# A change to a kernel

A Trainium2 kernel in raw Bass. Each change is traced through the code before it is run; then its result is given, and at the end why.

## The kernel

This version passes the check below. Parts that the changes do not touch are left out, as marked.

~~~python
import concourse.bass as bass
from concourse import mybir
from contextlib import ExitStack
def conv_stack_kernel(nc, x, conv_wT, conv_cT, conv_b, qkv_blocks, qk_bias, v_bias, gram_wT, gamma,
                      gate_wT, w13T, w2T, identity, ones, group_ones, edge_mask, expert_rank,
                      before, tables,
                      out):
    fp32, bf16 = mybir.dt.float32, mybir.dt.bfloat16
    ALU, ACT, AX = mybir.AluOpType, mybir.ActivationFunctionType, mybir.AxisListType.X
    AXY = mybir.AxisListType.XY
    B, C, SIDE = x.shape[0], x.shape[1], x.shape[2]
    N = SIDE * SIDE
    P = 128
    H = C // P
    T = B * N
    TILES = T // P
    CH = 512
    NCH = T // CH
    BPC = CH // N
    GROUP = 8
    K = 5
    NK = K * K
    REACH = (K // 2) * (SIDE + 1)
    WIN = 2 * REACH + 1
    ROW = P + 2 * REACH
    HEADS, D = 32, C // 32
    PARTS = 3
    KR = PARTS * PARTS * D
    HPG = 4
    NG = HEADS // HPG
    UPG = HPG * 4
    UNITS = NG * UPG
# ... lines 33 to 38 left out
    E = gate_wT.shape[1]
    TOP = 2
    PAIRS = TOP * TILES
    SLOTS = (TOP * T + E * (P - 1)) // P
    YROWS = T + P
# ... lines 44 to 46 left out
    EPS_NORM2 = 1e-24
    gram_dram = nc.dram_tensor("gram_rows", (TILES, P, ROW), fp32, kind="Internal").ap()
    part_dram = nc.dram_tensor("qk_parts", (2, C, PARTS, T), bf16, kind="Internal").ap()
    row_dram = nc.dram_tensor("token_rows", (YROWS, C + E), fp32, kind="Internal").ap()
    y_dram = nc.dram_tensor("pair_rows", (TOP * T + SLOTS * P, C), fp32, kind="Internal").ap()
    ctx = ExitStack()
    with ctx:
# ... lines 54 to 57 left out
        def view(t, off, dims, rows=P):
# ... lines 59 to 61 left out
            return bass.AP(t, off, [[width, rows]] + [list(d) for d in dims])
        x_res = sb("x_res", [P, H, T])
        x_hat = sb("x_hat", [P, H, T])
        work = sb("work", [P, H * T])
        e_ring = sb("e_ring", [P, ER, UW])
        scratch = sb("scratch", [P, 6144])
        q_stack = sb("q_stack", [KR, HPG, T], bf16)
        k_stack = sb("k_stack", [KR, HPG, T], bf16)
        v_slot = sb("v_slot", [P, B * H, HPG, HPG * D])
        w13_sb = sb("w13_sb", [P, H, E * 2 * C])
        w2_sb = sb("w2_sb", [P, H, E * C])
        conv_wT_sb = sb("conv_wT_sb", [P, H, C])
        conv_cT_sb = sb("conv_cT_sb", [NK, C])
# ... lines 75 to 83 left out
        ones_sb = sb("ones_sb", [P, P])
# ... lines 85 to 96 left out
        SPC = H * BPC
        stats = sb("stats", [P, NCH, SPC, 6])
        gn = sb("gn", [P, NCH, 4, SPC])
        gn_tmp = sb("gn_tmp", [P, NCH, SPC])
# ... lines 101 to 108 stand in the diff
        cor_t = view(e_ring, 0, [[1, T]], rows=NK)
        o_sb = scratch[:, 0:CH]
        parts = [buf.bitcast(bf16).rearrange("p (s a t) -> p s a t", s=2, a=PARTS)
                 for buf in (e_ring[:, 2:8, :].rearrange("p a b -> p (a b)"), scratch[:, :])]
        s_sum = x_hat[:, 0, 0:2 * P].rearrange("p (s n) -> p s n", s=2)
        s_ln = x_hat[:, 0, 2 * P:4 * P].rearrange("p (s n) -> p s n", s=2)
        s_inv = x_hat[:, 0, CH:CH + RS * P].rearrange("p (s n) -> p s n", s=RS)
# ... lines 116 to 119 left out
        rows = work[:, :].rearrange("p (t c) -> p t c", t=TILES)
# ... lines 121 to 128 left out
        gated = view(scratch, 4096, [[C, 2], [1, C]])
        gated_t = view(scratch, 4096 + 2 * C, [[C, 2], [1, C]])
        y_rows = view(scratch, 4096 + 4 * C, [[C, 4], [1, C]])
        y_back = [buf.rearrange("p (t c) -> p t c", t=TILES) for buf in (work[:, :], x_hat[:, :].rearrange("p h t -> p (h t)"))]
        COL = 11 * TILES * E
        POS, HI, LO = (COL + 128 + i * PAIRS for i in range(3))
# ... lines 135 to 141 left out
        AWAY = OWN_GATE + E
        RANK = 32
        HUGE = 3.0e38
        v_all = work[:, :].rearrange("p (t c) -> p t c", t=TILES)
# ... lines 146 to 152 stand in the diff
        def bank(i):
            return ps[:, i, :]
        def s_view(off, *dims):
            return view(scratch, off, dims)
        x_in = [sem(f"x_in{c}") for c in range(NCH)]
        first_in, conv_in, consts_in, w_in = sem("first_in"), sem("conv_in"), sem("consts_in"), sem("w_in")
        pool_init = sem("pool_init")
        gn_sums = [sem(f"gn_sums{k}") for k in range(4)]
        gn_group, gn_var, gn_rstd, gn_coef = (sem("gn_" + n) for n in ("group", "var", "rstd", "coef"))
        xhat_act, xhat_dve = sem("xhat_act"), sem("xhat_dve")
        dve_chain, act_chain = sem("dve_chain"), sem("act_chain")
        sq_done, n2_done, n2_floor, rn_done, fn_done = (sem(n) for n in ("sq_done", "n2_done", "n2_floor", "rn_done", "fn_done"))
        gram_done, gram_row = sem("gram_done"), sem("gram_row")
        gram_out = [sem(f"gram_out{c}") for c in range(NCH)]
        band_in = [sem(f"band_in{c}") for c in range(NCH)]
        parts_out = [sem(f"parts_out{n}") for n in range(2 * H)]
        cor_done, cor_tr, cor_t_done, y_done, relu_done, x1_done = (
            sem(n) for n in ("cor_done", "cor_tr", "cor_t_done", "y_done", "relu_done", "x1_done"))
        qk_done, part1, rest_done, part2, part3 = (
            sem(n) for n in ("qk_done", "part1", "rest_done", "part2", "part3"))
        v_done, v_stored = sem("v_done"), sem("v_stored")
        stack_in = [sem(f"stack_in{i}") for i in range(HPG)]
# ... lines 175 to 177 left out
        v_slot_ready = [sem(f"v_slot_ready{i}") for i in range(HPG)]
# ... lines 179 to 197 left out
        def slot_steps(eng, step):
# ... lines 199 to 201 left out
            with eng.Fori(0, (SLOTS - 7) // XR) as i:
# ... lines 203 to 206 left out
        def attention_steps(eng, step):
# ... lines 208 to 211 left out
            for u in range(LAG):
                step(UNITS + u, UNITS + u, u, NG, lambda k: k > u)
# ... lines 214 to 217 left out
        assert (SLOTS - 7) % XR == 0 and UPG % ER == 0
# ... lines 219 to 221 left out
        def _(sp):
            for c in range(NCH):
                for h in range(H):
                    sp.dma_start(x_res[:, h, c * CH:(c + 1) * CH].rearrange("p (b n) -> p b n", b=BPC),
                                 x[c * BPC:(c + 1) * BPC, h * P:(h + 1) * P].rearrange("b p y x -> p b (y x)")
                                 ).then_inc(x_in[c], 16)
                if c == 0:
                    for dst, src in ((conv_wT_sb[:], conv_wT.rearrange("h p o -> p h o")), (mask_sb[:], edge_mask),
                                     (conv_cT_sb[:], conv_cT), (conv_b_sb[:], conv_b)):
                        sp.dma_start(dst, src).then_inc(conv_in, 16)
# ... lines 232 to 235 left out
            for dst, src in later:
                sp.dma_start(dst, src).then_inc(consts_in, 16)
            sp.wait_ge(pool_init, 2)
            zeros = v_slot[:, :].rearrange("p a h d -> p (a h d)")
            sp.dma_start(row_dram[T:YROWS], zeros[:, 0:C + E]).then_inc(zero_out, 16)
            for c in range(NCH):
                sp.wait_ge(gram_row, TPC * (c + 1))
                sp.dma_start(gram_dram[c * TPC:(c + 1) * TPC].rearrange("t p r -> p t r"),
                             view(scratch, GST + (c % 2) * TPC * ROW, [[ROW, TPC], [1, ROW]])
                             ).then_inc(gram_out[c], 16)
                sp.wait_ge(gram_out[c], 16)
# ... lines 247 to 252 stand in the diff
                             ).then_inc(stack_in[i], 16)
# ... lines 254 to 281 stand in the diff
                             rows[:, c * TPC:(c + 1) * TPC]).then_inc(row_out, 16)
            sp.wait_ge(comb_done, 1)
            sp.dma_start(row_dram[0:T, C:C + E].rearrange("(t p) e -> p t e", p=P),
                         s_view(7 * TILES * E, [E, TILES], [1, E])).then_inc(row_out, 16)
            for i in range(YR):
                sp.wait_ge(y_out[i], 16 * ((SLOTS - i + YR - 1) // YR))
            for b in range(B):
                for k in range(TOP):
                    sp.dma_start(y_back[k][:, H * b:H * (b + 1)],
                                 y_dram[k * T + b * N:k * T + (b + 1) * N].rearrange("(t p) c -> p t c", p=P)
                                 ).then_inc(y_in[b], 16)
            for b in range(B):
                sp.wait_ge(x4_done, b + 1)
                sp.dma_start(out[b].rearrange("(h p) y x -> p h (y x)", p=P),
                             x_res[:, :, b * N:(b + 1) * N]).then_inc(out_done, 16)
            sp.wait_ge(out_done, 16 * B)
        @block.gpsimd
        def _(pool):
            nc.gpsimd.memset(view(scratch, GST, [[1, 2 * TPC * ROW]]), 0.0).then_inc(pool_init, 1)
            nc.gpsimd.memset(v_slot[:], 0.0).then_inc(pool_init, 1)
            pool.wait_ge(pool_init, 2)
            for n, (s, c) in enumerate(QK_TILES):
                pool.wait_ge(part2, n + 1)
                nc.gpsimd.tensor_tensor(parts[s // 2][:, s % 2, 2, c * CH:(c + 1) * CH], rest[:, n % 4],
                                        parts[s // 2][:, s % 2, 1, c * CH:(c + 1) * CH], ALU.subtract).then_inc(part3, 1)
            def weights(U, u):
                pool.wait_ge(r_done, U + 1)
                ev = e_ring[:, u % ER, :]
                nc.gpsimd.tensor_tensor(ev, ev, view(x_hat, CH + (u % RS) * P, [[0, BQ], [1, P], [0, 2]]), ALU.mult
                                        ).then_inc(norm_done, 1)
            with pool.Fori(0, NG) as g:
                for u in range(UPG):
                    weights(g * UPG + u, u)
# ... lines 315 to 320 left out
            nc.gpsimd.tensor_tensor(hot_hi[:, 0], hot_hi[:, 2], view(tab, TILE0, [[1, PAIRS], [0, SLOTS]]),
                                    ALU.mult).then_inc(tiles_scaled, 1)
# ... lines 323 to 325 left out
            def gather(k):
# ... lines 327 to 329 left out
                nc.gpsimd.indirect_dma_start(out=x_rows[:, k % XR], out_offset=None, in_=row_dram[:, :],
                                             in_offset=bass.IndirectOffsetOnAxis(ap=slot_x[:, k:k + 1], axis=0)
# ... lines 332 to 334 left out
            for k in range(SLOTS):
# ... lines 336 to 338 left out
                nc.gpsimd.indirect_dma_start(out=y_dram[:, :], in_=y_rows[:, k % YR], in_offset=None,
                                             out_offset=bass.IndirectOffsetOnAxis(ap=slot_y[:, k:k + 1], axis=0)
# ... lines 341 to 344 left out
        def _(act):
# ... lines 346 to 350 left out
            for dst, src in ((group_sb[:], group_ones), (ones_sb[:], ones), (ident[:], identity)):
                act.dma_start(dst, src).then_inc(first_in, 16)
            def power(dst, src, done):
                link(nc.scalar.activation(dst, src, ACT.Ln))
                nc.scalar.activation(dst, dst, ACT.Exp, scale=-0.5).then_inc(done, 1)
            def deviation(k, c, n=1):
                act.wait_ge(gn_var, gn_calls(k, c))
                power(gn[:, c:c + n, 2], gn[:, c:c + n, 1], gn_rstd)
            def normalise(k, c):
                act.wait_ge(gn_coef, gn_calls(k, c))
                for i in range(BPC):
                    cols = slice((c * BPC + i) * N, (c * BPC + i + 1) * N)
                    nc.scalar.activation(x_hat[:, 0, cols], x_res[:, 0, cols], ACT.Identity,
                                         bias=gn[:, c, 3, i:i + 1], scale=gn[:, c, 2, i:i + 1]).then_inc(xhat_act, 1)
# ... lines 365 to 367 left out
            def squares_of(c):
                act.wait_ge(xhat_act, BPC * (c + 1))
                act.wait_ge(xhat_dve, BPC * (c + 1))
                nc.scalar.activation(view(work, c * CH, [[T, H], [1, CH]]), x_hat[:, :, c * CH:(c + 1) * CH],
# ... lines 372 to 378 stand in the diff
                for o in range(H):
                    act.wait_ge(y_done, H * d + o + 1)
                    if d >= 1:
                        act.wait_ge(x1_done, d)
                    nc.scalar.activation(view(scratch, YB + o * CH, [[1, CH]]), bank(CONV_BANK[d % 2][o]), ACT.Relu,
                                         bias=conv_b_sb[:, o:o + 1]).then_inc(relu_done, 1)
            def first_part(n):
# ... lines 386 to 389 left out
                nc.scalar.activation(parts[s // 2][:, s % 2, 0, c * CH:(c + 1) * CH], bank(QK_BANK[n]), ACT.Identity,
                                     bias=qk_bias_sb[:, s % 2:s % 2 + 1]).then_inc(part1, 1)
            def second_part(n):
                s, c = QK_TILES[n]
                act.wait_ge(rest_done, n + 1)
                nc.scalar.activation(parts[s // 2][:, s % 2, 1, c * CH:(c + 1) * CH], rest[:, n % 4], ACT.Copy).then_inc(part2, 1)
            def qk_tile(n):
                first_part(n)
                if n >= 1:
                    second_part(n - 1)
# ... lines 400 to 430 stand in the diff
            nc.scalar.activation(ones_bf[:], ones_sb[:], ACT.Copy).then_inc(act_chain, 1)
            chain[0] += 2
            def fill_v(g, i):
                nc.scalar.activation(view(v_slot, i * (HPG * D + D), [[HPG * HPG * D, B * H], [1, D]]),
                                     view(work, g * (HPG * D) + i * D, [[C, B * H], [1, D]]),
                                     ACT.Copy).then_inc(v_slot_ready[i], 1)
            def exponentials(U, v, u):
                act.wait_ge(sub_done, U + 1)
                if later_than(U, ER):
# ... lines 440 to 446 stand in the diff
                nc.scalar.activation(s_ln[:, u % 2], s_sum[:, u % 2], ACT.Ln).then_inc(ln_done, 1)
            def inverse(U, u):
                act.wait_ge(ln_done, U + 1)
# ... lines 450 to 452 left out
            def evacuate(g):
                act.wait_ge(pv_done, g * UPG)
                nc.scalar.activation(o_sb, bank(6), ACT.Copy).then_inc(acc_out, 1)
            def attention_step(U, v, u, g, has):
# ... lines 457 to 463 left out
                if u in (0, 1, 2, LAG) and has(u + 1) and has(0):
                    i = min(u, HPG - 1)
                    act.wait_ge(pv_done, g * UPG - 4 * (HPG - 1 - i))
# ... lines 467 to 469 left out
            act.wait_ge(part3, 2 * H * NCH)
            for i in range(HPG):
                fill_v(0, i)
            attention_steps(act, attention_step)
            deviation(2, 0)
            normalise(2, 0)
# ... lines 476 to 479 left out
            for b in range(B + 1):
                if b < B:
                    act.wait_ge(tr2_done, b + 1)
                    nc.scalar.activation(xt[:, b % 2], bank(b % 2), ACT.Copy).then_inc(xt_done, 1)
# ... lines 484 to 486 left out
                    nc.scalar.activation(xxt[:, b % 2], bank(2), ACT.Copy).then_inc(xx_out, 1)
                if b + 1 < NCH:
                    deviation(2, b + 1)
                    normalise(2, b + 1)
                if b >= 4:
                    row_copy(b - 4)
                if b >= 3 and b % 2 == 1:
                    deviation(3, (b - 3) // 2)
                    normalise(3, (b - 3) // 2)
            deviation(3, NCH - 1)
            normalise(3, NCH - 1)
# ... lines 498 to 522 left out
        def _(dve):
# ... lines 524 to 531 left out
            def statistics(k, c):
                for h in range(H):
                    for i in range(BPC):
                        b = c * BPC + i
                        count(nc.vector.bn_stats(stats[:, c, h * BPC + i], x_res[:, h, b * N:(b + 1) * N]))
                dve.wait_ge(dve_chain, chain[0])
                square, mean, scaled = (view(stats, c * SPC * 6 + i, [[6, SPC], [3, 2]]) for i in range(3))
                link(nc.vector.tensor_tensor(square, mean, mean, ALU.mult))
                nc.vector.scalar_tensor_tensor(out=square, in0=scaled, scalar=2.0 / N, in1=square, op0=ALU.mult,
                                               op1=ALU.add).then_inc(gn_sums[k], 1)
            def variance(k, c, n=1):
                dve.wait_ge(gn_group, gn_calls(k, c))
                pg = view(ps, GN_BANK[k] * CH, [[2 * SPC, n], [2, SPC], [1, 2]])
                mean, var, tmp = gn[:, c:c + n, 0], gn[:, c:c + n, 1], gn_tmp[:, 0:n]
                link(nc.vector.tensor_copy(mean, pg[:, :, :, 1]))
                link(nc.vector.tensor_tensor(tmp, mean, mean, ALU.mult))
                link(nc.vector.tensor_tensor(var, pg[:, :, :, 0], tmp, ALU.subtract))
                nc.vector.tensor_scalar(var, var, 0.0, EPS, ALU.max, ALU.add).then_inc(gn_var, 1)
            def second_half(k, c, n=1):
                dve.wait_ge(gn_rstd, gn_calls(k, c))
                mean, var, rstd = (gn[:, c:c + n, i] for i in range(3))
                tmp = gn_tmp[:, 0:n]
                link(nc.vector.scalar_tensor_tensor(out=tmp, in0=rstd, scalar=-0.5, in1=rstd, op0=ALU.mult, op1=ALU.mult))
                link(nc.vector.tensor_tensor(tmp, tmp, var, ALU.mult))
                link(nc.vector.scalar_tensor_tensor(out=rstd, in0=tmp, scalar=1.5, in1=rstd, op0=ALU.add, op1=ALU.mult))
                nc.vector.scalar_tensor_tensor(out=gn[:, c:c + n, 3], in0=mean, scalar=-1.0, in1=rstd, op0=ALU.mult,
                                               op1=ALU.mult).then_inc(gn_coef, 1)
                dve.wait_ge(gn_coef, gn_calls(k, c))
                for j in range(c, c + n):
                    for i in range(BPC):
                        cols = slice((j * BPC + i) * N, (j * BPC + i + 1) * N)
                        nc.vector.tensor_scalar(x_hat[:, 1, cols], x_res[:, 1, cols], gn[:, j, 2, BPC + i:BPC + i + 1],
# ... lines 564 to 570 stand in the diff
                    dve.wait_ge(pool_init, 1)
                if c >= 2:
                    dve.wait_ge(gram_out[c - 2], 16)
                for t in range(TPC):
                    i, hb = c * TPC + t, t % 2
                    dve.wait_ge(gram_done, i + 1)
# ... lines 577 to 586 stand in the diff
                if d == 0:
                    dve.wait_ge(conv_in, 16 * CONV)
                nc.vector.tensor_tensor(view(scratch, COR + d * TPC * NK, [[NK, TPC], [K, K], [1, K]]),
                                        view(scratch, BAND + d * TPC * WIN, [[WIN, TPC], [1, K], [SIDE, K]]),
                                        view(mask_sb, 0, [[0, TPC], [1, K], [0, K]]), ALU.mult).then_inc(cor_done, 1)
            def add_conv(d):
                dve.wait_ge(relu_done, H * (d + 1))
                xr = x_res[:, :, d * CH:(d + 1) * CH]
                nc.vector.tensor_tensor(xr, xr, view(scratch, YB, [[CH, H], [1, CH]]), ALU.add).then_inc(x1_done, 1)
                dve.wait_ge(x1_done, d + 1)
            def qk_tile(n):
                s, c = QK_TILES[n]
                dve.wait_ge(part1, n + 1)
                if n == 3:
                    dve.wait_ge(y_done, H * NCH)
                if n >= 4:
                    dve.wait_ge(part3, n - 3)
                nc.vector.scalar_tensor_tensor(out=rest[:, n % 4], in0=bank(QK_BANK[n]), scalar=qk_bias_sb[:, s % 2:s % 2 + 1],
                                               in1=parts[s // 2][:, s % 2, 0, c * CH:(c + 1) * CH], op0=ALU.add,
                                               op1=ALU.subtract).then_inc(rest_done, 1)
                dve.wait_ge(v_done, n + 1)
                nc.vector.tensor_tensor(v_all[:, n].rearrange("p (r d) -> p r d", d=D),
                                        ps[:, 6 + n % 2, 0:C].rearrange("p (r d) -> p r d", d=D),
                                        view(v_bias_sb, 0, [[0, HEADS], [1, D]]), ALU.add).then_inc(v_stored, 1)
            dve.wait_ge(x_in[0], 16 * H)
            statistics(0, 0)
            variance(0, 0)
            second_half(0, 0)
            for c in range(1, NCH):
                dve.wait_ge(x_in[c], 16 * H)
                statistics(0, c)
            floor_of_norms(0)
            variance(0, 1, NCH - 1)
            gram_rows(0)
# ... lines 621 to 651 stand in the diff
            def maximum(U, v, u):
                dve.wait_ge(scores_done, U + 1)
                if later_than(U, 2):
                    dve.wait_ge(sub_done, U - 1)
# ... lines 656 to 662 left out
            def add_heads(g, group):
                dve.wait_ge(acc_tr, group)
                xr = view(x_res, g * (HPG * D) - HPG * D, [[T, H], [N, B], [1, HPG * D]])
                nc.vector.tensor_tensor(xr, xr, view(ps, 7 * CH, [[N, H], [HPG * D, B], [1, HPG * D]]),
# ... lines 667 to 675 left out
            add_heads(NG, NG)
            dve.wait_ge(x2_added, NG)
            statistics(2, 0)
            statistics(2, 1)
            variance(2, 0)
            second_half(2, 0)
            def choose(c, chunks, call):
# ... lines 683 to 687 left out
                def best(logit, top, hot):
# ... lines 689 to 691 left out
                    link(nc.vector.tensor_tensor(per_token(3), per_token(3), view(rank_sb, 0, [[0, tiles], [1, E]]), ALU.mult))
# ... lines 693 to 699 left out
                link(nc.vector.scalar_tensor_tensor(out=per_token(1), in0=per_token(4), scalar=-HUGE, in1=per_token(0),
                                                    op0=ALU.mult, op1=ALU.add))
# ... lines 702 to 704 left out
            for b in range(B + 1):
# ... lines 706 to 710 left out
                if b >= 1:
# ... lines 712 to 714 left out
                    nc.vector.scalar_tensor_tensor(out=xr, in0=ps[:, 4, :].rearrange("p (h n) -> p h n", h=H),
                                                   scalar=gamma_sb[:, 0:1], in1=xr, op0=ALU.mult, op1=ALU.add
                                                   ).then_inc(x3_done, 1)
                if b == 2:
                    dve.wait_ge(x3_done, b)
                    statistics(3, 0)
                if b + 1 < NCH:
                    if b == 1:
                        statistics(2, b + 2)
                    variance(2, b + 1)
                    second_half(2, b + 1)
                    if b == 0:
                        statistics(2, b + 2)
# ... lines 728 to 767 left out
            link(nc.vector.tensor_tensor(s_view(9 * TILES * E, [TILES * E, TOP], [1, TILES * E]),
                                         s_view(4 * TILES * E, [TILES * E, TOP], [1, TILES * E]),
                                         s_view(8 * TILES * E, [0, TOP], [1, TILES * E]), ALU.mult))
            pos, hi, lo = (s_view(o, [1, PAIRS]) for o in (POS, HI, LO))
            link(nc.vector.tensor_reduce(pos, s_view(9 * TILES * E, [E, PAIRS], [1, E]), AX, ALU.add))
            link(nc.vector.tensor_scalar(hi, pos, 1.0 / P, -(P - 1) / (2.0 * P), ALU.mult, ALU.add))
            link(nc.vector.tensor_scalar(hi, hi, ROUND, None, ALU.add))
            link(nc.vector.tensor_scalar(hi, hi, ROUND, None, ALU.subtract))
            nc.vector.scalar_tensor_tensor(out=lo, in0=hi, scalar=-float(P), in1=pos, op0=ALU.mult, op1=ALU.add
# ... lines 777 to 780 left out
            nc.vector.tensor_scalar(hot_hi[:, 1], hot_hi[:, 2], tab[:, PLACE:PLACE + 1], None, ALU.mult).then_inc(hots_done, 1)
# ... lines 782 to 789 left out
            link(nc.vector.tensor_scalar(empty, in_tile, 0.0, tab[:, PAD:PAD + 1], ALU.is_equal, ALU.mult))
            link(nc.vector.tensor_tensor(empty, empty, of_tile, ALU.add),
                 nc.vector.tensor_scalar(away, view(tab, KNUM, [[1, SLOTS]]), float(P), float(T), ALU.mult, ALU.add))
            nc.vector.scalar_tensor_tensor(out=slot_x[:], in0=in_tile, scalar=-1.0, in1=empty, op0=ALU.add, op1=ALU.add
                                           ).then_inc(plan_done, 1)
            link(nc.vector.scalar_tensor_tensor(out=away, in0=in_tile, scalar=0.0, in1=away, op0=ALU.is_equal, op1=ALU.mult))
            link(nc.vector.scalar_tensor_tensor(out=away, in0=second, scalar=float(T), in1=away, op0=ALU.mult, op1=ALU.add))
# ... lines 797 to 805 left out
            def slot_step(s, r, body):
                if body(s):
# ... lines 808 to 810 left out
                    nc.vector.tensor_tensor(s_view(OWN_GATE, [1, E]), x_rows[:, r, C:C + E],
                                            view(scratch, s * E + OWN, [[1, E]]), ALU.mult).then_inc(gate_own, 1)
                    dve.wait_ge(gate_own, s + 1)
                    nc.vector.tensor_reduce(view(scratch, s + GATE, [[1, 1]]), s_view(OWN_GATE, [1, E]), AX, ALU.add
                                            ).then_inc(gate_done, 1)
                if body(s - 1):
# ... lines 817 to 819 left out
                    nc.vector.tensor_tensor(gated[:, (r + 1) % 2], ps[:, (r + 1) % 2, C:2 * C], gelu1[:, (r + 1) % 2],
                                            ALU.mult).then_inc(gated_done, 1)
                if body(s - 3):
# ... lines 823 to 825 left out
                    nc.vector.tensor_scalar(y_rows[:, (r + 1) % YR], ps[:, 6 + (r + 1) % 2, 0:C],
                                            view(scratch, (s - 3) + GATE, [[1, 1]]), None, ALU.mult).then_inc(ye_out, 1)
# ... lines 828 to 838 left out
                                            ).then_inc(x4_done, 1)
        @block.tensor
        def _(pe):
            def group_norm(k, c, n=1):
# ... lines 843 to 848 stand in the diff
                last.then_inc(gn_group, 1)
            def normed(k, b):
                pe.wait_ge(xhat_act, B * k + b + 1)
                pe.wait_ge(xhat_dve, B * k + b + 1)
# ... lines 853 to 860 stand in the diff
                normed(0, BPC * (c + 1) - 1)
                for t in range(TPC):
                    i, hb = c * TPC + t, t % 2
                    if i >= 2:
                        pe.wait_ge(gram_row, i - 1)
                    q0 = (i // 2) * N + (P - REACH if hb else 0)
                    for h in range(H):
                        last = nc.tensor.matmul(ps[:, 2 + i % 2, 0:ROW - REACH], x_hat[:, h, i * P:(i + 1) * P],
                                                x_hat[:, h, q0:q0 + ROW - REACH], start=(h == 0), stop=(h == H - 1))
                    last.then_inc(gram_done, 1)
            def conv_features(d, o):
                if d == 0:
                    pe.wait_ge(conv_in, 16 * CONV)
                normed(0, BPC * (d + 1) - 1)
                if d >= 2:
                    pe.wait_ge(relu_done, H * (d - 2) + o + 1)
                for h in range(H):
                    nc.tensor.matmul(bank(CONV_BANK[d % 2][o]), conv_wT_sb[:, h, o * P:(o + 1) * P],
# ... lines 879 to 885 stand in the diff
                last.then_inc(cor_tr, 1)
            def conv_correlations(d):
                pe.wait_ge(cor_t_done, d + 1)
                for o in range(H):
                    nc.tensor.matmul(bank(CONV_BANK[d % 2][o]), conv_cT_sb[:, o * P:(o + 1) * P], cor_t[:, d * CH:(d + 1) * CH],
                                     start=False, stop=True).then_inc(y_done, 1)
            def qk_tile(n):
                s, c = QK_TILES[n]
                h = s // 2
                if n == 0:
                    pe.wait_ge(consts_in, 16 * LATER)
                    pe.wait_ge(gram_row, TILES)
                    pe.wait_ge(relu_done, H * (NCH - 1))
                normed(1, BPC * (c + 1) - 1)
                if n == 2 * NCH:
                    pe.wait_ge(relu_done, H * NCH)
                if n >= 2:
                    pe.wait_ge(rest_done, n - 1 if n < 2 * NCH else n - 3)
                nc.tensor.matmul(bank(QK_BANK[n]), qkv_sb[:, s % 2], x_hat[:, h, c * CH:(c + 1) * CH],
                                 start=True, stop=True).then_inc(qk_done, 1)
                normed(1, n // 2)
                if n >= 2:
                    pe.wait_ge(v_stored, n - 1)
                for h in range(H):
                    last = nc.tensor.matmul(ps[:, 6 + n % 2, h * P:(h + 1) * P], x_hat[:, h, n * P:(n + 1) * P],
                                            qkv_sb[:, 2], start=True, stop=True)
                last.then_inc(v_done, 1)
            group_norm(0, 0)
            conv_features(0, 0)
            norms(0)
            group_norm(0, 1, NCH - 1)
            gram(0)
# ... lines 918 to 941 stand in the diff
                if u % 4 == 0:
                    pe.wait_ge(stack_in[i], (g + 1) * ((PARTS + 1) * 16))
                if later_than(U, SLOT):
                    pe.wait_ge(exp_done, U - SLOT + 1)
                for b in range(B):
                    last = nc.tensor.matmul(view(ps, 2 * (v % SLOT) * CH + (b // 2) * (2 * P) + b % 2, [[2, P]]),
# ... lines 948 to 951 left out
            def subtract(U, v, u):
                pe.wait_ge(max_done, U + 1)
                for j in range(2):
                    last = nc.tensor.matmul(bank(2 * (v % SLOT) + j), ident_neg[:],
# ... lines 956 to 989 left out
            transpose_heads(NG)
            group_norm(2, 0)
            group_norm(2, 1)
# ... lines 993 to 1010 left out
            def ranks(c):
                pe.wait_ge(mask_done, (1, 2, 2, 3)[c])
                if c == 0:
                        pe.wait_ge(gn_var, gn_calls(3, NCH - 1))
                for t in range(c * TPC, (c + 1) * TPC):
                    nc.tensor.matmul(ps[:, 7, RANK + t * E:RANK + (t + 1) * E], before_bf[:], mask_bf[:, t],
                                     start=(t == 0), stop=True, skip_group_check=True)
                    last = nc.tensor.matmul(view(ps, 7 * CH + RANK + (t + 1) * E, [[E, TILES - t], [1, E]]), ones_bf[:],
# ... lines 1019 to 1021 left out
            for b in range(B + 1):
# ... lines 1023 to 1038 left out
                if b >= 3 and b % 2 == 1:
                    group_norm(3, (b - 3) // 2)
# ... lines 1041 to 1060 left out
                if b == 1 or b == 2:
                    group_norm(2, b + 1)
# ... lines 1063 to 1066 left out
            group_norm(3, NCH - 1)
# ... lines 1068 to 1076 left out
            for q in range(4):
                pe.wait_ge(hots_done, q + 2)
                for j in range(q * PAIRS // 4, (q + 1) * PAIRS // 4):
                    n = 2 if j < TILES else 3
# ... lines 1081 to 1087 stand in the diff
                    pe.wait_ge(xr_in[r], (s - r) * (16 // XR) + 16)
                    if not isinstance(s, int) or s >= 2:
                        pe.wait_ge(xt_out, s - 1)
                    for h in range(H):
                        last = nc.tensor.transpose(ps[:, 2 + r % 2, h * P:(h + 1) * P], x_rows[:, r, h * P:(h + 1) * P], ident[:])
                    last.then_inc(xtr_done, 1)
                if body(s - 1):
                    e = pe.value_load(slot_e[0:1, bass.ds(s - 1, 1)], min_val=0, max_val=E - 1)
# ... lines 1096 to 1098 left out
                    for h in range(H):
                        last = nc.tensor.matmul(bank((r + 1) % 2), x_turned[:, (r + 1) % 2, h * P:(h + 1) * P],
                                                w13_sb[:, h, bass.ds(e * (2 * C), 2 * C)], start=(h == 0), stop=(h == H - 1))
# ... lines 1102 to 1109 left out
                if body(s - 3):
                    e = pe.value_load(slot_e[0:1, bass.ds(s - 3, 1)], min_val=0, max_val=E - 1)
# ... lines 1112 to 1114 left out
                    for f in range(2):
                        last = nc.tensor.matmul(ps[:, 6 + (r + 1) % 2, 0:C], gated_t[:, (r + 1) % 2, f * P:(f + 1) * P],
                                                w2_sb[:, f, bass.ds(e * C, C)], start=(f == 0), stop=(f == 1))
# ... lines 1118 to 1128 left out
def _arrays(x, L0_conv_conv_w, L0_conv_conv_b, L1_conv_w_qkv, L1_conv_b_qkv, L2_conv_W, L2_conv_gamma,
# ... lines 1130 to 1132 left out
    C, P, D, S, K = 256, 128, 8, 16, 5
    E = L3_conv_w1.shape[0]
# ... lines 1135 to 1137 left out
    for s in range(3):
        for r in range(P // D):
            blocks[s, r * D:(r + 1) * D, r * D:(r + 1) * D] = w_qkv[s * D:(s + 1) * D].T
    w13T = np.stack([np.asarray(L3_conv_w1), np.asarray(L3_conv_w3)], 1)
# ... lines 1142 to 1145 left out
    TILES, T = 16, 2048
    SLOTS = (2 * T + E * (P - 1)) // P
    place = np.arange(P)[:, None]
    tables = np.concatenate([np.broadcast_to(np.arange(P), (P, P)), np.broadcast_to(np.arange(SLOTS), (P, SLOTS)),
                             np.broadcast_to(np.tile(np.arange(TILES) * P, 2), (P, 2 * TILES)), place + 1, T + 1 + place], 1)
    return {
        "x": np.asarray(x),
        "conv_wT": conv_w[:, :C].T.reshape(2, P, C),
        "conv_cT": conv_w[:, C:].T,
        "conv_b": np.asarray(L0_conv_conv_b).reshape(2, P).T,
# ... lines 1156 to 1158 left out
        "gram_wT": np.asarray(L2_conv_W).T.reshape(2, P, C),
        "gamma": np.broadcast_to(np.asarray(L2_conv_gamma).reshape(1, 1), (P, 1)),
        "gate_wT": np.asarray(L3_conv_gate_w).T,
        "w13T": w13T.transpose(3, 0, 1, 2).reshape(2, P, E * 2 * C),
# ... lines 1163 to 1187 left out
~~~

## The check

Each version is built for the chip and then run in the instruction-level simulator with its race detector on. The run must end, and the outputs must be finite and agree with the reference within bounds. A version can fail by a data race, a semaphore race, a deadlock, NaN or inf, wrong values, a read of memory that it has not written, or a refusal by the build. The simulator fills memory that was never written with NaN and refuses most reads of bytes that still belong to an earlier tile.

## Change 1, to the kernel above

~~~diff
--- before.py
+++ after.py
@@ -101,8 +101,8 @@
         m_bf = sb("m_bf", [P, 2, P], bf16)
         ps = ctx.enter_context(nc.psum_tensor("ps", [P, 8, CH], fp32))
         TPC = CH // P
-        rnorm = [scratch[:, i * CH:(i + 1) * CH] for i in range(2)]
-        GST = 2 * CH
+        rnorm = [scratch[:, i * CH:(i + 1) * CH] for i in range(NCH)]
+        GST = NCH * CH
         BAND = GST + 2 * TPC * ROW
         COR = BAND + TILES * WIN
         YB = COR + TILES * NK
@@ -146,7 +146,7 @@
         GN_BANK = (5, 5, 7, 7)
         QK_TILES = [(s, c) for half in range(H) for c in range(NCH) for s in (2 * half, 2 * half + 1)]
         QK_BANK = [2 + n % 2 if n < 2 * NCH else n % 4 for n in range(2 * H * NCH)]
-        TAIL_QK = ((0,), (1, 2), (3, 4))
+        NORM_BANK = 5
         def gn_calls(k, c):
             return (1 if c == 0 else 2) if k == 0 else 2 + NCH * (k - 1) + c + 1
         CONV_BANK = ((6, 7), (1, 4))
@@ -247,6 +247,8 @@
                 skew = bass.AP(gram_dram.tensor, c * TPC * P * ROW, [[ROW + 1, P], [P * ROW, TPC], [1, WIN]])
                 sp.dma_start(view(scratch, BAND + c * TPC * WIN, [[WIN, TPC], [1, WIN]]), skew
                              ).then_inc(band_in[c], 16)
+            weights = ([(w13_sb[:, h, n * 2 * C:(n + 1) * 2 * C], w13T[h, :, n * 2 * C:(n + 1) * 2 * C]) for n in range(E) for h in range(H)]
+                       + [(w2_sb[:, f, n * 2 * C:(n + 1) * 2 * C], w2T[f, :, n * 2 * C:(n + 1) * 2 * C]) for n in range(E // 2) for f in range(2)])
             def load_stack(g, i):
                 row = (g * HPG + i) * D * PARTS * T
                 sp.dma_start(q_stack[:, i, :], bass.AP(part_dram.tensor, row, [[0, PARTS], [T, D * PARTS], [1, T]])
@@ -254,28 +256,31 @@
                 for a in range(PARTS):
                     k_src = bass.AP(part_dram.tensor, row + C * PARTS * T + a * T, [[PARTS * T, D], [0, PARTS], [1, T]])
                     sp.dma_start(k_stack[a * PARTS * D:(a + 1) * PARTS * D, i, :], k_src).then_inc(stack_in[i], 16)
-            def store_parts(h, s):
-                sp.dma_start(bass.AP(part_dram.tensor, (s * C + h * P) * PARTS * T, [[PARTS * T, P], [T, PARTS], [1, T]]),
-                             parts[h][:, s]).then_inc(parts_out[2 * h + s], 16)
+            def store_parts(h, s, lo, hi, n):
+                sp.wait_ge(part3, n)
+                sp.dma_start(bass.AP(part_dram.tensor, (s * C + h * P) * PARTS * T + lo, [[PARTS * T, P], [T, PARTS], [1, hi - lo]]),
+                             parts[h][:, s, :, lo:hi]).then_inc(parts_out[2 * h + s], 16)
             for s in range(2):
-                sp.wait_ge(part3, 2 * NCH - 1 + s)
-                store_parts(0, s)
+                store_parts(0, s, 0, T - CH, 2 * NCH - 3 + s)
+            for s in range(2):
+                store_parts(0, s, T - CH, T, 2 * NCH - 1 + s)
             for n in range(2):
-                sp.wait_ge(parts_out[n], 16)
+                sp.wait_ge(parts_out[n], 32)
             for i in range(HPG):
                 load_stack(0, i)
             for s in range(2):
-                sp.wait_ge(part3, 4 * NCH - 1 + s)
-                store_parts(1, s)
+                store_parts(1, s, 0, T, 4 * NCH - 1 + s)
             for n in range(2, 4):
                 sp.wait_ge(parts_out[n], 16)
             for i in range(HPG):
                 sp.wait_ge(scores_done, 4 * (i + 1))
                 load_stack(1, i)
-            with sp.Fori(1, NG - 1) as g:
+            for g in range(1, NG - 1):
                 for i in range(HPG):
                     sp.wait_ge(scores_done, g * UPG + 4 * (i + 1))
                     load_stack(g + 1, i)
+                    sp.dma_start(*weights[(g - 1) * HPG + i]).then_inc(w_in, 16)
+            assert (NG - 2) * HPG == len(weights)
             for c in range(NCH):
                 sp.wait_ge(row_done, BPC * (c + 1))
                 sp.dma_start(row_dram[c * CH:(c + 1) * CH, 0:C].rearrange("(t p) c -> p t c", p=P),
@@ -372,7 +377,7 @@
                                      ACT.Square).then_inc(sq_done, 1)
             def inverse_norms(c):
                 act.wait_ge(n2_floor, c + 1)
-                power(rnorm[c % 2], rnorm[c % 2], rn_done)
+                power(rnorm[c], rnorm[c], rn_done)
             def conv_out(d):
                 if d == 0:
                     act.wait_ge(conv_in, 16 * CONV)
@@ -400,31 +405,34 @@
             deviation(0, 0)
             normalise(0, 0)
             squares_of(0)
-            act.wait_ge(x_in[NCH - 1], 16 * H)
-            for dst, src in ((w13_sb[:, 0, :], w13T[0]), (w13_sb[:, 1, :], w13T[1]), (w2_sb[:, 0, :], w2T[0]), (w2_sb[:, 1, :], w2T[1])):
-                act.dma_start(dst, src).then_inc(w_in, 16)
             inverse_norms(0)
             deviation(0, 1, NCH - 1)
-            for c in range(1, NCH):
+            for c in (1, 2):
                 normalise(0, c)
                 squares_of(c)
-            for t in range(1, NCH):
-                inverse_norms(t)
-                if t >= 2:
-                    deviation(1, t - 2)
-                    normalise(1, t - 2)
-                conv_out(t - 1)
+            inverse_norms(1)
+            normalise(0, 3)
+            squares_of(3)
+            conv_out(0)
+            inverse_norms(2)
+            conv_out(1)
+            inverse_norms(3)
+            deviation(1, 0)
+            normalise(1, 0)
+            conv_out(2)
             act.wait_ge(consts_in, 16 * LATER)
-            deviation(1, NCH - 2)
-            normalise(1, NCH - 2)
-            for n in TAIL_QK[0] + TAIL_QK[1]:
-                qk_tile(n)
-            conv_out(NCH - 1)
-            for n in TAIL_QK[2]:
-                qk_tile(n)
-            deviation(1, NCH - 1)
-            normalise(1, NCH - 1)
-            for n in range(5, 2 * H * NCH):
+            deviation(1, 1)
+            qk_tile(0)
+            normalise(1, 1)
+            qk_tile(1)
+            conv_out(3)
+            deviation(1, 2)
+            normalise(1, 2)
+            qk_tile(2)
+            qk_tile(3)
+            deviation(1, 3)
+            normalise(1, 3)
+            for n in range(4, 2 * H * NCH):
                 qk_tile(n)
             second_part(2 * H * NCH - 1)
             nc.scalar.activation(before_bf[:], before_sb[:], ACT.Copy).then_inc(act_chain, 1)
@@ -440,7 +448,7 @@
                     act.wait_ge(pv_done, U - ER + 1)
                 elif U == 2:
                     for s in range(2):
-                        act.wait_ge(parts_out[s], 16)
+                        act.wait_ge(parts_out[s], 32)
                 nc.scalar.activation(e_ring[:, u % ER, :], score_banks(v), ACT.Exp).then_inc(exp_done, 1)
             def logarithm(U, u):
                 act.wait_ge(sum_done, U + 1)
@@ -564,7 +572,7 @@
                                                 gn[:, j, 3, BPC + i:BPC + i + 1], ALU.mult, ALU.add).then_inc(xhat_dve, 1)
             def floor_of_norms(c):
                 dve.wait_ge(n2_done, c + 1)
-                nc.vector.tensor_scalar(rnorm[c % 2], bank(0), EPS_NORM2, None, ALU.max).then_inc(n2_floor, 1)
+                nc.vector.tensor_scalar(rnorm[c], bank(NORM_BANK), EPS_NORM2, None, ALU.max).then_inc(n2_floor, 1)
             def gram_rows(c):
                 dve.wait_ge(rn_done, c + 1)
                 if c == 0:
@@ -577,10 +585,10 @@
                     off = GST + (c % 2) * TPC * ROW + t * ROW + (0 if hb else REACH)
                     q0 = (t // 2) * N + (P - REACH if hb else 0)
                     nc.vector.tensor_tensor(view(scratch, off, [[1, ROW - REACH]]), ps[:, 2 + i % 2, 0:ROW - REACH],
-                                            rnorm[c % 2][:, q0:q0 + ROW - REACH], ALU.mult).then_inc(gram_row, 1)
+                                            rnorm[c][:, q0:q0 + ROW - REACH], ALU.mult).then_inc(gram_row, 1)
             def turned_correlations(d):
                 dve.wait_ge(cor_tr, d + 1)
-                nc.vector.tensor_tensor(cor_t[:, d * CH:(d + 1) * CH], ps[0:NK, 0, :], rnorm[d % 2][0:NK], ALU.mult
+                nc.vector.tensor_tensor(cor_t[:, d * CH:(d + 1) * CH], ps[0:NK, 0, :], rnorm[d][0:NK], ALU.mult
                                         ).then_inc(cor_t_done, 1)
             def correlations(d):
                 dve.wait_ge(band_in[d], 16)
@@ -621,31 +629,35 @@
             second_half(0, 1, NCH - 1)
             for t in range(1, NCH):
                 floor_of_norms(t)
-                if t >= 2:
-                    variance(1, t - 2)
                 correlations(t - 1)
                 if t >= 2:
-                    second_half(1, t - 2)
+                    add_conv(t - 2)
+                if t >= 3:
+                    variance(1, t - 3)
                 gram_rows(t)
+                if t >= 3:
+                    second_half(1, t - 3)
                 turned_correlations(t - 1)
-                add_conv(t - 1)
-                statistics(1, t - 1)
+                if t >= 2:
+                    statistics(1, t - 2)
             dve.wait_ge(consts_in, 16 * LATER)
-            variance(1, NCH - 2)
-            second_half(1, NCH - 2)
-            for n in TAIL_QK[0]:
-                qk_tile(n)
-            correlations(NCH - 1)
-            turned_correlations(NCH - 1)
-            for n in TAIL_QK[1]:
-                qk_tile(n)
-            add_conv(NCH - 1)
-            statistics(1, NCH - 1)
-            for n in TAIL_QK[2]:
-                qk_tile(n)
-            variance(1, NCH - 1)
-            second_half(1, NCH - 1)
-            for n in range(5, 2 * H * NCH):
+            add_conv(2)
+            correlations(3)
+            variance(1, 1)
+            turned_correlations(3)
+            second_half(1, 1)
+            statistics(1, 2)
+            qk_tile(0)
+            qk_tile(1)
+            variance(1, 2)
+            add_conv(3)
+            second_half(1, 2)
+            statistics(1, 3)
+            qk_tile(2)
+            qk_tile(3)
+            variance(1, 3)
+            second_half(1, 3)
+            for n in range(4, 2 * H * NCH):
                 qk_tile(n)
             def by_position(ap):
                 return ap.rearrange("p (q n k) -> p n q k", q=BQ, k=2)
@@ -843,6 +855,8 @@
                 pe.wait_ge(gn_sums[k], c + n)
                 if (k, c) != (0, 0):
                     pe.wait_ge(gn_var, gn_calls(k, c) - 1)
+                if k < 2 and (k, c) != (0, 0):
+                    pe.wait_ge(n2_floor, 1 if k == 0 else NCH)
                 for i in range(2):
                     last = nc.tensor.matmul(view(ps, GN_BANK[k] * CH, [[2 * SPC, n], [2, SPC], [1, 2]]), group_sb[:],
                                             stats[:, c:c + n, :, 3 * i:3 * i + 2], start=(i == 0), stop=(i == 1))
@@ -853,8 +867,11 @@
             pe.wait_ge(first_in, 16 * FIRST)
             def norms(c):
                 pe.wait_ge(sq_done, c + 1)
+                pe.wait_ge(gn_var, 1 if c == 0 else 2)
+                if c >= 1:
+                    pe.wait_ge(n2_floor, c)
                 for h in range(H):
-                    last = nc.tensor.matmul(bank(0), ones_sb[:], work[:, h * T + c * CH:h * T + (c + 1) * CH],
+                    last = nc.tensor.matmul(bank(NORM_BANK), ones_sb[:], work[:, h * T + c * CH:h * T + (c + 1) * CH],
                                             start=(h == 0), stop=(h == H - 1))
                 last.then_inc(n2_done, 1)
             def gram(c):
@@ -879,7 +896,8 @@
                                      x_hat[:, h, d * CH:(d + 1) * CH], start=(h == 0), stop=False)
             def turn_correlations(d):
                 pe.wait_ge(cor_done, d + 1)
-                pe.wait_ge(n2_floor, min(d + 2, NCH))
+                if d >= 1:
+                    pe.wait_ge(cor_t_done, d)
                 for t in range(TPC):
                     last = nc.tensor.transpose(ps[0:NK, 0, t * P:(t + 1) * P],
                                                view(scratch, COR + (d * TPC + t) * NK, [[1, NK]]), ident[:])
@@ -918,24 +936,23 @@
             conv_features(0, 1)
             for t in range(1, NCH):
                 norms(t)
-                if t >= 2:
-                    group_norm(1, t - 2)
+                conv_features(t, 0)
+                if t >= 3:
+                    group_norm(1, t - 3)
                 gram(t)
                 turn_correlations(t - 1)
-                conv_features(t, 0)
+                conv_features(t, 1)
                 conv_correlations(t - 1)
-                conv_features(t, 1)
-            group_norm(1, NCH - 2)
-            for n in TAIL_QK[0]:
-                qk_tile(n)
-            turn_correlations(NCH - 1)
-            for n in TAIL_QK[1]:
-                qk_tile(n)
-            conv_correlations(NCH - 1)
-            for n in TAIL_QK[2]:
-                qk_tile(n)
-            group_norm(1, NCH - 1)
-            for n in range(5, 2 * H * NCH):
+            group_norm(1, 1)
+            qk_tile(0)
+            turn_correlations(3)
+            qk_tile(1)
+            conv_correlations(3)
+            group_norm(1, 2)
+            qk_tile(2)
+            qk_tile(3)
+            group_norm(1, 3)
+            for n in range(4, 2 * H * NCH):
                 qk_tile(n)
             def scores(U, v, u, g):
                 i, mh, nh = u // 4, (u // 2) % 2, u % 2
@@ -1081,7 +1098,7 @@
                     last = nc.tensor.matmul(ps[:, 4, 0:n * SLOTS], hot_lo[:, j], hot_hi[:, 0:n, j],
                                             start=(j == 0), stop=(j == PAIRS - 1), skip_group_check=True)
             last.then_inc(slots_done, 1)
-            pe.wait_ge(w_in, 64)
+            pe.wait_ge(w_in, 16 * (NG - 2) * HPG)
             pe.wait_ge(experts_done, 1)
             def slot_step(s, r, body):
                 if body(s):
~~~

### Trace

1. Hunks in order.
- `rnorm` grows from 2 slots to NCH, and `GST = NCH * CH` shifts BAND, COR and YB in scratch.
- `NORM_BANK = 5` replaces TAIL_QK.
- SP builds a `weights` list. `store_parts` takes lo, hi and n; `parts_out[0..1]` now reach 32; the sp Fori is unrolled with weight DMAs on w_in.
- ACT: `rnorm[c]`, no weight DMAs, no x_in wait, new issue order; exponentials wait for 32.
- DVE: floor reads bank 5; gram_rows and turned_correlations use `rnorm[c]`/`rnorm[d]`; new order.
- PE: group_norm and norms gain gn_var/n2_floor waits; turn_correlations waits on cor_t_done; new order; the w_in total changes.

2. Does scratch still fit? P=128, C=256, H=2, N=256, T=2048, CH=512, NCH=4, TPC=4, REACH=34, WIN=69, ROW=196. GST=2048; BAND=2048+1568=3616; COR=3616+16*69=4720; YB=4720+16*25=5120; the end is 5120+2*512=6144. Scratch has 6144 columns, so it fits exactly. The Pool memset covers 2048..3615, clear of the rnorm slots at 0..2047.

3. Bank 5 now has two kinds of user. PE writes and DVE reads, in this order:
- group_norm(0,0); variance gives gn_var 1.
- norms(0) waits gn_var>=1; floor gives n2_floor 1.
- group_norm(0,1,3) waits gn_var>=1 and n2_floor>=1; variance gives gn_var 2.
- norms(1) waits gn_var>=2 and n2_floor>=1; norms(2) and norms(3) wait n2_floor>=2 and >=3.
- group_norm(1,0) comes after norms(3), waiting n2_floor>=4 and gn_var>=2; (1,1) waits gn_var>=3, and so on.
Each write follows the previous read's completion semaphore. The PSUM page's bank × quadrant collision cannot arise here.

4. Bank 0 belongs to the transposes alone in this phase. turn_correlations(d) waits `cor_t_done, d` for d>=1, so the preceding DVE read has ended. Tile n=8 takes bank 0 after `rest_done` >= 5, which DVE reaches after turned(3).

5. Conv banks: d=0,2 use 6,7 and d=1,3 use 1,4. conv_features(2,0) waits relu_done>=1, (2,1) >=2, (3,0) >=3, (3,1) >=4. The V matmul of n=0 into bank 6 waits relu_done>=6, and the d=2 outputs are then read. QK n=9 in bank 1 follows the n=8 wait for relu_done>=8. Gram banks 2,3 are released by gram_row>=16 at n=0.

6. Can the new order deadlock? First trips. DVE floor(0) needs norms(0), which needs sq_done 1 and gn_var 1. variance(0,1,3) needs group_norm(0,1,3), which needs n2_floor 1, already issued by DVE. ACT inverse_norms(0) then deviation(0,1,3) gives gn_rstd 2, and second_half supplies xhat_dve 8. At t=1, PE norms(1) needs squares_of(1); ACT issues normalise and squares for 1 and 2, then inverse_norms(1), needing n2_floor 2. DVE floor(1) sits before gram_rows(1), which needs rn_done 2 and gram(1). turn(0) follows gram(1), and turned(0) then feeds conv_correlations(0).

7. t=2. PE norms(2) gives n2_done 3. conv_features(2,0) waits relu 1, from conv_out(0), which needs y_done 1, already issued on PE. DVE goes floor(2), correlations(1), add_conv(0) at relu 2, gram_rows(2) at rn_done 3, turned(1), statistics(1,0). ACT inverse_norms(2) needs n2_floor 3, already given. SP fills band_in[1] after gram_row 8.

8. t=3. norms(3) then conv_features(3,0) at relu 3: conv_out(1) needs y_done 3 and x1_done>=1, both earlier. DVE floor(3), correlations(2), add_conv(1) at relu 4, then variance(1,0) at gn_group 3. PE group_norm(1,0) needs gn_sums[1]>=1, from t=2. ACT inverse_norms(3) gives rn_done 4, then deviation(1,0) gives gn_rstd 3. second_half(1,0) comes before turned(2), and ACT normalise(1,0) precedes conv_out(2), so its coefficients arrive. No cycle.

9. Tail. PE group_norm(1,1) has gn_sums[1]=2. qk_tile(0) needs xhat counts 10, met by chunk 0. turn(3) follows it; DVE correlations(3) and variance(1,1) precede turned(3). ACT qk_tile(0) has only first_part(0), then normalise(1,1) waits gn_coef 4, which DVE issues after turned(3); turned(3) needs only PE. ACT qk_tile(1) includes second_part(0) and waits rest_done 1: DVE qk_tile(0) needs part1 1 and v_done 1. conv_out(3) needs y_done 8, issued after PE qk_tile(1). DVE variance(1,2) needs gn_group 5, with PE group_norm(1,2) at gn_sums 3; add_conv(3) takes relu 8; second_half(1,2) takes gn_rstd 5, which ACT issues after conv_out(3). PE qk_tile(2) needs xhat 12 and rest_done 1. group_norm(1,3) needs gn_sums 4, and n=4 needs 14. All of these advance.

10. Could stage-1 x_hat writes hit stage-0 readers? The chunk 0 rewrite follows gn_group 3, after gram(0) and conv_features(0,*) on PE, whose matmuls complete in order. Chunks 1 to 3 follow group_norm(1,1..3), all after conv_features(3,1). ACT squares are covered through sq_done and n2_done.

11. Statistics versus conv add: statistics(1,0) follows add_conv(0), (1,1) add_conv(1), (1,2) add_conv(2), (1,3) add_conv(3), each with the internal `x1_done, d + 1` wait. add_conv's write of x_res follows ACT's normalise(0,*), because relu_done comes later on ACT. YB reuse is held by `x1_done, d`.

12. `rest` is defined in lines left out. The n==3 wait on y_done 8 is still there, and DVE saw relu_done 6 before n=0, so the cor_t readers of d<=2 are also finished if the two overlap.

13. Removed x_in wait: ACT reads chunks 1..3 behind gn_coef 2, and DVE took every x_in before that. That wait's DMAs left with it.

14. Is the early store too early? n=4 is (s0,c2) and n=5 is (s1,c2). part3>=5 and >=6 cover columns 0..1535 of s=0 and s=1. The rest uses >=7 and >=8, for n=6 and n=7. part3 implies part2 and part1 of the same tile. Destination [P,3,1536] with offset +lo matches the source slice. Two DMAs share one semaphore, but the printed waits ask for the full 32; the DMA page warns only of intermediate values. Half 1 still uses one DMA, with 16.

15. Weights: 2E+2(E//2)=24 for E=8, matching (8-2)*4. The w13 slices cover 8*512=4096 columns per h and w2 4*512=2048. w_in totals 384, and the PE waits 16*6*4=384. The indices (g-1)*4+i run 0..23. The Python loop gives load_stack plain integers g+1 = 2..7.

16. parts[1] overlays all of scratch from n=8. PE's n=8 waits rest_done>=5, after DVE's turned(3) and add_conv(3), so rnorm, COR and YB are dead by then. Wait lines in first_part are left out.

17. Weighing: no fault found. The riskiest new access is the norm matmul sharing bank 5 with the group statistics, closed by `pe.wait_ge(gn_var, 1 if c == 0 else 2)` and the n2_floor waits. The remaining risk is in unseen lines that might wait on parts_out or w_in. The forecast is a pass.

Verdict before the run: it passes the check (chance of passing: 88 in 100).

### Result

The version passed the check. It also gave the right result on a Trainium2 chip.

## Why change 1 passed

A near version deadlocked:

~~~text
DeadlockException: Deadlock detected!
simulate(): machine quiescent with 34 timeline(s) still parked — deadlock:
  core 0 I-2488: parked on SemWait { wait: SyncWait { sync_type: semaphore, id: 122, ant_name: Some("n2_done"), wait_mode: sem_ge_imm, wait_value: Some(4), wait_reg: None }, receive_overhead_ns: 7 }
  core 0 I-340: parked on SemWait { wait: SyncWait { sync_type: semaphore, id: 149, ant_name: Some("part2"), wait_mode: sem_ge_imm, wait_value: Some(1), wait_reg: None }, receive_overhead_ns: 35 }
[cut]
~~~

From that version to this one:

~~~diff
--- before.py
+++ after.py
@@ -938,10 +938,10 @@
                 norms(t)
                 conv_features(t, 0)
+                if t >= 3:
+                    group_norm(1, t - 3)
                 gram(t)
                 turn_correlations(t - 1)
                 conv_features(t, 1)
                 conv_correlations(t - 1)
-                if t >= 2:
-                    group_norm(1, t - 2)
             group_norm(1, 1)
             qk_tile(0)
~~~

The tightest place is bank 5, which now holds both the norm sums and the group statistics. `group_norm` gained `pe.wait_ge(n2_floor, 1 if k == 0 else NCH)`, so `group_norm(1, 0)` needs n2_floor 4. The fourth increment comes from `floor_of_norms(3)`, which waits for n2_done 4, and that comes from `norms(3)` on the PE queue itself. The rule comes from the code: a PE wait must not stand ahead of the PE instruction that leads to its increment. `if t >= 3:` with `group_norm(1, t - 3)` places the call after `norms(3)`.

The near version called `group_norm(1, t - 2)` at the end of the t=2 trip. There n2_floor can only reach 3, and `norms(3)` stands behind the wait. Its message shows a wait for n2_done at 4, which only `floor_of_norms(3)` makes. The Pool wait for part2 at 1 is downstream, since no qk tile had been reached. The PE's own parked line is cut, so its place is likely, read from the code. The near version would also have issued `group_norm(1, 1)` twice; its run stopped before that.

The trace in hindsight. The forecast was right. Step 3 decided it, with "group_norm(1,0) comes after norms(3), waiting n2_floor>=4", and step 8 followed that trip on DVE and ACT. Recounted: gn_calls(1, 0) is 3, so the waits are gn_var 2 and n2_floor 4.

Step 14 is false in "the DMA page warns only of intermediate values": the page also warns of two DMAs in flight sharing one semaphore. Its conclusion holds, because the printed waits take all 32 from both.

Step 15 takes E=8 from the assert, as E is not printed. Steps 12 and 16 leave unseen lines open (`rest`, the waits in `first_part`), and step 17 doubts unseen waits on parts_out or w_in. The simulator and chip passes show no failure from these.

To carry over. When a bank gains a second user and its writer gains a wait for the last of several reads, check that every same-queue instruction leading to that count is issued before the wait, at each call site in the loop.
